# A change to a kernel

A Trainium2 kernel in raw Bass. Each change is traced through the code before it is run; then its result is given, and at the end why.

## The inputs

From the reference program:

~~~python
kernel_name = 'mk_hybrid_d4_jaxref_r8_c36e2b'
~~~

The reference program's inputs, by name, type and shape:

~~~text
L0_attn_a_hidden_states: float32 [2, 1024, 128]
L0_attn_a_Wq: float32 [128, 128]
L0_attn_a_Wk: float32 [128, 128]
L0_attn_a_Wv: float32 [128, 128]
L0_attn_a_Wb: float32 [4, 128]
L0_attn_a_conv_q_w: float32 [128, 4]
L0_attn_a_conv_k_w: float32 [128, 4]
L0_attn_a_conv_v_w: float32 [128, 4]
L0_attn_a_fir_short_filt: float32 [4, 32, 5]
L0_attn_a_fir_long_filt: float32 [4, 32, 64]
L0_attn_a_gate_W1: float32 [128, 144]
L0_attn_a_gate_b1: float32 [128]
L0_attn_a_gate_W2: float32 [4, 128]
L0_attn_a_gate_b2: float32 [4]
L0_attn_a_gate_copy_bias: float32 [4]
L0_attn_a_gate_log_temp: float32 [4]
L0_attn_a_o_norm_w: float32 [32]
L0_attn_a_Wo: float32 [128, 128]
L0_attn_b_W_in: float32 [512, 128]
L0_attn_b_conv_w: float32 [256, 4]
L0_attn_b_conv_b: float32 [256]
L0_attn_b_W_x: float32 [40, 256]
L0_attn_b_W_dt: float32 [256, 8]
L0_attn_b_b_dt: float32 [256]
L0_attn_b_A_log: float32 [256, 16]
L0_attn_b_D: float32 [256]
L0_attn_b_W_out: float32 [128, 256]
L0_ffn_ln_g: float32 [128]
L0_ffn_ln_b: float32 [128]
L0_ffn_abel_w: float32 [128, 128]
L0_ffn_abel_b: float32 [128]
L0_ffn_gate_w_moe: float32 [128, 8]
L0_ffn_gate_b_moe: float32 [8]
L0_ffn_w1: float32 [8, 128, 512]
L0_ffn_b1: float32 [8, 512]
L0_ffn_w2: float32 [8, 512, 128]
L0_ffn_b2: float32 [8, 128]
L0_ffn_gens: float32 [3, 128, 128]
L0_ffn_mix_w: float32 [256, 1]
L0_ffn_mix_b: float32 [1]
L1_attn_a_Wq: float32 [128, 128]
L1_attn_a_Wk: float32 [128, 128]
L1_attn_a_Wv: float32 [128, 128]
L1_attn_a_Wo: float32 [128, 128]
L1_attn_b_w_qk: float32 [128, 128]
L1_attn_b_w_v: float32 [128, 128]
L1_attn_b_w_out: float32 [128, 128]
L1_attn_b_b_out: float32 [128]
L1_attn_b_rotations: float32 [16, 8, 4]
L1_ffn_w1_w: float32 [512, 128]
L1_ffn_w1_s: float32 [512]
L1_ffn_w2_w: float32 [512, 128]
L1_ffn_w2_s: float32 [512]
L1_ffn_h1_w: float32 [512, 512]
L1_ffn_h1_s: float32 [512]
L1_ffn_h2_w: float32 [512, 512]
L1_ffn_h2_s: float32 [512]
L1_ffn_w3_w: float32 [128, 512]
L1_ffn_w3_s: float32 [128]
L2_attn_a_mu0: float32 [128]
L2_attn_a_W_x0: float32 [160, 128]
L2_attn_a_W_x2: float32 [128, 160]
L2_attn_a_x_bias: float32 [5, 128]
L2_attn_a_W_r: float32 [64, 128]
L2_attn_a_W_w1: float32 [64, 128]
L2_attn_a_W_w2: float32 [64, 64]
L2_attn_a_b_w2: float32 [64]
L2_attn_a_W_k: float32 [64, 128]
L2_attn_a_W_v: float32 [128, 128]
L2_attn_a_W_g: float32 [128, 128]
L2_attn_a_bonus: float32 [4, 16]
L2_attn_a_gn_weight: float32 [128]
L2_attn_a_gn_bias: float32 [128]
L2_attn_a_W_o: float32 [128, 128]
L2_attn_b_WQ: float32 [128, 128]
L2_attn_b_WK: float32 [128, 128]
L2_attn_b_WV: float32 [128, 128]
L2_ffn_router_w: float32 [128, 16]
L2_ffn_wg_r: float32 [16, 128, 32]
L2_ffn_wu_r: float32 [16, 128, 32]
L2_ffn_wd_r: float32 [16, 32, 128]
L2_ffn_wg_s: float32 [2, 128, 64]
L2_ffn_wu_s: float32 [2, 128, 64]
L2_ffn_wd_s: float32 [2, 64, 128]
L3_attn_a_queries_weight: float32 [128, 128]
L3_attn_b_Wq: float32 [128, 128]
L3_attn_b_bq: float32 [128]
L3_attn_b_Wk: float32 [128, 128]
L3_attn_b_bk: float32 [128]
L3_attn_b_Wv: float32 [128, 128]
L3_attn_b_bv: float32 [128]
L3_attn_b_Wo: float32 [128, 128]
L3_attn_b_bo: float32 [128]
L3_ffn_Wg: float32 [128, 8]
L3_ffn_W1: float32 [8, 128, 512]
L3_ffn_b1: float32 [8, 512]
L3_ffn_W2: float32 [8, 512, 128]
L3_ffn_b2: float32 [8, 128]
~~~

## The kernel

This version passes the check below. Parts that the changes do not touch are left out, as marked.

~~~python
from contextlib import ExitStack, contextmanager
import numpy as np
import concourse.bass as bass
from concourse import mybir
F32 = mybir.dt.float32
BF16 = mybir.dt.bfloat16
U32 = mybir.dt.uint32
ALU = mybir.AluOpType
ACT = mybir.ActivationFunctionType
AX = mybir.AxisListType
P = 128
D = 128
BATCH = 2
SEQ = 1024
NTOK = BATCH * SEQ
# ... lines 16 to 49 left out
def blk(i, n=BLK):
    return slice(i * n, (i + 1) * n)
# ... lines 52 to 63 left out
    nc, PS = k.nc, k.PS
# ... lines 65 to 68 left out
            def _(pool):
                beside(pool, Link(pool, pool_own))
        @block.tensor
        def _(pe):
            def center(b):
                nc.tensor.matmul(PS[:, b, :], k.center_mat[:, :], src[:, blk(b)], start=True, stop=True).then_inc(centered, 1)
            def variance(b):
                pe.wait_ge(squared, b + 1)
                nc.tensor.matmul(PS[:, 4 + b, :], k.mean_mat[:, :], sq[:, blk(b)], start=True, stop=True).then_inc(var_ready, 1)
            center(0)
            center(1)
            variance(0)
            center(2)
            variance(1)
            center(3)
            variance(2)
            variance(3)
# ... lines 86 to 107 left out
        def _(dve):
            for b in range(NBLK):
                dve.wait_ge(root_done, b + 1)
                nc.vector.tensor_tensor(dst[:, blk(b)], PS[:, b, :], rstd[:, blk(b)], ALU.mult).then_inc(scaled, 1)
def layernorm_twice(k, src, once, twice, gain, shift, beside=None):
    nc, PS = k.nc, k.PS
# ... lines 114 to 118 left out
            def _(pool):
                beside(pool, Link(pool, pool_own))
# ... lines 121 to 204 left out
            def _(pe):
                for t in range(NTILE):
                    mm = nc.tensor.matmul(k.PS[:, 0, t * E:(t + 1) * E], k.XN[:, blk(t, P)], router, start=True, stop=True)
                mm.then_inc(logits_ready, 1)
                pe.wait_ge(oh_done, 1)
                for q in range(kinds):
                    for b in range(NBLK):
                        if q:
                            pe.wait_ge(copied, (q - 1) * NBLK + b + 1)
                        for j in range(BLK // P):
                            mm = nc.tensor.transpose(k.PS[0:E, 1 + b, blk(j, P)], OH[:, q, 4 * b + j, :], k.ident[:, :])
                        mm.then_inc(turned, 1)
            @block.scalar
            def _(act):
                act.wait_ge(shifted, 1)
                if mode == "softmax2":
                    nc.scalar.activation(SC[:, 3, :], SC[:, 0, :], ACT.Sigmoid)
                    nc.scalar.activation(SC[:, 2, :], SC[:, 0, :], ACT.Sigmoid, scale=-1.0).then_inc(exp_done, 1)
                else:
                    nc.scalar.activation(SC[:, 1, :], SC[:, 0, :], ACT.Exp)
                    nc.scalar.activation(EX[:, :, :], EX[:, :, :], ACT.Exp).then_inc(exp_done, 1)
# ... lines 226 to 284 left out
def l3_ffn(k):
    nc, PS, W = k.nc, k.PS, k.W
# ... lines 287 to 289 left out
    with ExitStack() as st:
# ... lines 291 to 328 left out
        with stage(nc, "cleared", "logits_ready", "shifted", "exp_done", "picked", "ranked", "counted", "in_tile", "in_place", "named", "numbered", "found", "placed", "turned", "rows_copied",
# ... lines 330 to 336 left out
            def _(sp):
                for b in range(NBLK):
                    sp.wait_ge(rows_copied, b + 1)
                    sp.dma_start(x_rows[blk(b), :].rearrange("(t p) d -> p t d", p=P), XT[:, TB * b:TB * b + TB, :]).then_inc(rows_stored, 16)
                if fresh:
                    for q in range(2):
                        sp.dma_start(y_rows[blk(q, NTOK), :].rearrange("(t p) d -> p t d", p=P), YG[:, q, :, :]).then_inc(cleared, 16)
                sp.wait_ge(filled, fill_base + 16 * TILES)
                for b in range(NBLK):
                    for q in range(2):
                        sp.dma_start(YG[:, q, TB * b:TB * b + TB, :], y_rows[q * NTOK + b * BLK:q * NTOK + (b + 1) * BLK, :].rearrange("(t p) d -> p t d", p=P)).then_inc(back[b], 16)
            @block.gpsimd
            def _(pool):
# ... lines 350 to 353 left out
                def fill(e):
# ... lines 355 to 537 left out
def expm_product(k):
    nc, PS, g = k.nc, k.PS, k.W["L0_ffn_gens"]
# ... lines 540 to 543 left out
    with ExitStack() as st:
        def sb(n):
            return k.sbuf(st, n, [P, 2, 3, P], F32)
        G2, G4 = sb("ex_g2"), sb("ex_g4")
# ... lines 548 to 589 left out
            def _(act):
                for s in range(2):
                    act.wait_ge(g2_ready, s + 1)
                    nc.scalar.activation(G2[:, s, :, :], triple(s), ACT.Identity).then_inc(g2_copied, 1)
                for s in range(2):
                    act.wait_ge(g4_ready, s + 1)
                    nc.scalar.activation(G4[:, s, :, :], triple(2 + s), ACT.Identity).then_inc(g4_copied, 1)
                for i in range(SQ - 1):
                    act.wait_ge(square_ready, 2 * i + 2)
                    nc.scalar.activation(T[(i + 1) % 2][:, 1, :, :], triple(2 + 2 * i + 1), ACT.Identity).then_inc(square_copied, 1)
# ... lines 600 to 634 left out
def l0_ffn(k):
    nc, PS, W = k.nc, k.PS, k.W
# ... lines 637 to 645 left out
    with ExitStack() as st:
# ... lines 647 to 655 left out
        FIRST, COUNT, FULL = sb("mr_first", [P, E]), sb("mr_count", [P, E]), sb("mr_full", [P, E, NTILE])
# ... lines 657 to 695 left out
        with stage(nc, "logits_ready", "parted", "gated", "picked", "ranked", "counted", "in_tile", "in_place", "named", "numbered", "found", "placed", "stepped", "turned", "rows_copied",
# ... lines 697 to 703 left out
            def _(sp):
                for b in range(NBLK):
                    sp.wait_ge(rows_copied, b + 1)
                    sp.dma_start(x_rows[blk(b), :].rearrange("(t p) d -> p t d", p=P), XT[:, TB * b:TB * b + TB, :]).then_inc(rows_stored, 16)
                sp.wait_ge(filled, fill_base + 16 * TILES)
                for b in range(NBLK):
                    for q in range(2):
                        sp.dma_start(YG[:, q, TB * b:TB * b + TB, :], y_rows[q * NTOK + b * BLK:q * NTOK + (b + 1) * BLK, :].rearrange("(t p) d -> p t d", p=P)).then_inc(back[b], 16)
            @block.gpsimd
            def _(pool):
                def fetch(n):
                    pool.indirect_dma_start(out=XS[:, n, :], out_offset=None, in_=x_rows[:, :], in_offset=bass.IndirectOffsetOnAxis(ap=FROM[:, n:n + 1], axis=0)).then_inc(fetched[n % RINGS], 16)
                def fill(n):
# ... lines 717 to 727 left out
            def _(pe):
# ... lines 729 to 748 left out
                def output(n, step):
# ... lines 750 to 756 left out
                    mm.then_inc(y_ready, 1)
# ... lines 758 to 832 left out
            def _(act):
# ... lines 834 to 848 left out
                for n in range(TILES):
                    step = nc.values_load(STEPS[0:1, 1, n:n + 1], engines=[mybir.EngineType.Activation], min_val=0, max_val=(E - 1) * C, skip_runtime_bounds_check_because=within)
                    if n >= 3:
                        act.wait_ge(y_ready, n - 2)
# ... lines 853 to 868 left out
            def _(dve):
                own = Link(dve, own_d)
                def place(q):
# ... lines 872 to 877 left out
                    nc.vector.tensor_tensor(INTILE[:, q, :, :], NUMBERS[:, :].unsqueeze(1).to_broadcast([P, NTILE, TILES]), TILE[:, q, :].unsqueeze(2).to_broadcast([P, NTILE, TILES]), ALU.is_equal).then_inc(in_tile, 1)
                    own(nc.vector.scalar_tensor_tensor(out=LOW[:, q, :], in0=TILE[:, q, :], scalar=-float(P), in1=SLOT[:, q, :], op0=ALU.mult, op1=ALU.add))
                    for t in range(NTILE):
                        nc.vector.tensor_scalar(INPLACE[:, q, t, :], PLACES[:, :], LOW[:, q, t:t + 1], None, ALU.is_equal).then_inc(in_place, 1)
                        if t == 0:
                            dve.wait_ge(in_tile, q + 1)
                            nc.vector.tensor_tensor(PAYLOAD[:, q, :, 1, :], INTILE[:, q, :, :], NAMES[:, q, :].unsqueeze(2).to_broadcast([P, NTILE, TILES]), ALU.mult).then_inc(numbered, 1)
# ... lines 885 to 894 left out
                for q in range(2):
                    nc.vector.tensor_tensor(OH[:, q, :, :], io, IF[:, q, :].unsqueeze(2).to_broadcast([P, NTILE, E]), ALU.is_equal).then_inc(picked, 1)
# ... lines 897 to 918 left out
                own(nc.vector.tensor_scalar(OVER[:, :], WHOSE[:, :], float(NTOK + P), -float(NTOK), ALU.is_ge, ALU.mult))
# ... lines 920 to 933 left out
                def take(n):
                    step = nc.values_load(STEPS[0:1, 2, n:n + 1], engines=[mybir.EngineType.DVE], min_val=0, max_val=(E - 1) * D, skip_runtime_bounds_check_because=within)
                    dve.wait_ge(y_ready, n + 1)
# ... lines 937 to 985 left out
def l1_ffn(k):
    nc, PS, W = k.nc, k.PS, k.W
    C = 4
    layernorm(k, k.X, k.XN)
    with ExitStack() as st:
# ... lines 991 to 993 left out
        with nc.Fori(0, NTOK - BLK + 1, BLK) as tb:
            with stage(nc, "g_ready", "g_done", "a_done", "h1_ready", "h1_done", "h2_ready", "h2_done", "y_ready", "added") as (block, g_ready, g_done, a_done, h1_ready, h1_done, h2_ready, h2_done, y_ready, added):
                @block.tensor
                def _(pe):
# ... lines 998 to 1015 left out
                    mm.then_inc(y_ready, 1)
                @block.scalar
                def _(act):
                    for c in range(C):
                        act.wait_ge(g_ready, c + 1)
                        nc.scalar.activation(G[:, c, :], PS[:, c, :], ACT.Silu, scale=W["L1_ffn_w1_s"][:, c:c + 1]).then_inc(g_done, 1)
                    for c in range(C):
                        act.wait_ge(h1_ready, c + 1)
                        nc.scalar.activation(HB[:, c, :], PS[:, c, :], ACT.Gelu, scale=W["L1_ffn_h1_s"][:, c:c + 1]).then_inc(h1_done, 1)
                    for c in range(C):
                        act.wait_ge(h2_ready, c + 1)
                        act.wait_ge(a_done, c + 1)
                        nc.scalar.activation(G[:, c, :], PS[:, 4 + c, :], ACT.Gelu, scale=W["L1_ffn_h2_s"][:, c:c + 1]).then_inc(h2_done, 1)
                @block.vector
                def _(dve):
                    for c in range(C):
                        dve.wait_ge(g_done, c + 1)
                        nc.vector.scalar_tensor_tensor(out=HA[:, c, :], in0=PS[:, 4 + c, :], scalar=W["L1_ffn_w2_s"][:, c:c + 1], in1=G[:, c, :], op0=ALU.mult, op1=ALU.mult).then_inc(a_done, 1)
                    dve.wait_ge(y_ready, 1)
                    xb = k.X[:, bass.ds(tb, BLK)]
                    nc.vector.scalar_tensor_tensor(out=xb, in0=PS[:, 0, :], scalar=W["L1_ffn_w3_s"], in1=xb, op0=ALU.mult, op1=ALU.add).then_inc(added, 1)
                    dve.wait_ge(added, 1)
def l2_ffn(k):
    nc, PS, W = k.nc, k.PS, k.W
# ... lines 1040 to 1042 left out
    with ExitStack() as st:
        G = k.sbuf(st, "l2f_G", [P, C + 1, BLK], F32)
        H = k.sbuf(st, "l2f_H", [P, C + 1, BLK], F32)
        with nc.Fori(0, NTOK - BLK + 1, BLK) as tb:
            with stage(nc, "up_ready", "g_done", "h_half", "h_done", "y_ready", "added") as (block, up_ready, g_done, h_half, h_done, y_ready, added):
                @block.tensor
                def _(pe):
# ... lines 1050 to 1064 left out
                    mm.then_inc(y_ready, 1)
                @block.scalar
                def _(act):
                    for c in range(C + 1):
                        act.wait_ge(up_ready, c + 1)
                        nc.scalar.activation(G[:, c, :], PS[:, 3 * (c % 2), :], ACT.Silu).then_inc(g_done, 1)
                @block.vector
                def _(dve):
                    for c in range(C + 1):
                        dve.wait_ge(g_done, c + 1)
                        if c < C:
                            nc.vector.tensor_tensor(G[:, c, :], PS[:, 3 * (c % 2) + 1, :], G[:, c, :], ALU.mult).then_inc(h_half, 1)
                            dve.wait_ge(h_half, c + 1)
                            nc.vector.tensor_tensor(H[:, c, :], PS[:, 3 * (c % 2) + 2, :], G[:, c, :], ALU.mult).then_inc(h_done, 1)
                        else:
                            nc.vector.tensor_tensor(H[:, c, :], PS[:, 3 * (c % 2) + 1, :], G[:, c, :], ALU.mult).then_inc(h_done, 1)
                    dve.wait_ge(y_ready, 1)
                    xb = k.X[:, bass.ds(tb, BLK)]
                    nc.vector.tensor_tensor(xb, PS[:, 6, :], xb, ALU.add).then_inc(added, 1)
                    dve.wait_ge(added, 1)
NEG = -1e30
HG = 4
NT = SEQ // P
def zero_bank(nc, k, bank):
    return nc.tensor.matmul(k.PS[:, bank, :], k.zeros16[:, 0:P], k.zeros16[:, :], start=True, stop=False, skip_group_check=True)
# ... lines 1090 to 1092 left out
def head_attention(k, pre, causal):
    nc, PS, W = k.nc, k.PS, k.W
    HALF = NT // 2
    if causal:
        first = [(i, 0, min(i + 1, HALF) * P) for i in range(NT)] + [(i, BLK, (i + 1) * P) for i in range(HALF, NT)]
        first.sort()
        spans = [(j, j, NT) for j in range(NT)]
    else:
        first = [(i, max(i - 1, 0) * P, min(i + 2, NT) * P) for i in range(NT)]
        spans = [(j, max(j - 1, 0), min(j + 2, NT)) for j in range(NT)]
    second = []
    for h in range(2):
        second += [(h, j, max(lo, HALF * h) * P, min(hi, HALF * h + HALF) * P) for j, lo, hi in spans if lo < HALF * h + HALF and hi > HALF * h]
    G1, G2, NX, UNITS = len(first), len(second), 12, 4 * BATCH
    N1, N2 = HG * G1, HG * G2
# ... lines 1108 to 1113 stand in the diff
    RAW, FULL = (102, 105) if causal else (72, 75)
    with ExitStack() as st:
        def sb(n, shape, dt=F32):
            return k.sbuf(st, n, shape, dt)
        parts = nc.dram_tensor(pre + "parts", (2, 16, 3, 8, NTOK), BF16).ap()
        lows = nc.dram_tensor(pre + "lows", (2, 3, HG, BLK), BF16).ap()
        QX, KX = sb("at_qx", [P, 3, HG, SEQ], BF16), sb("at_kx", [P, 3, HG, SEQ], BF16)
        V1 = sb("at_v", [P, NTILE, 16, 9])
        MP, NM = sb("at_mp", [P, 2, 2, NT, HG]), sb("at_nm", [P, 2, HG, HALF])
        MH, MR = sb("at_mh", [16, 2, 3, P], BF16), sb("at_mr", [16, P])
        RQ = sb("at_rq", [P, 2, HALF, HG])
        ABOVE = sb("at_above", [P, 2, P], BF16)
        if causal:
            SLT = sb("at_slt", [P, 16])
            KROWS = sb("at_krows", [P, SEQ], BF16)
# ... lines 1129 to 1133 left out
        def load(sp, u):
            heads, tokens = slice(HG * (u % 4), HG * (u % 4) + HG), blk(u // 4, SEQ)
            for n in range(3):
                rows = slice(24 * n, 24 * n + 24)
                sp.dma_start(QX[rows, u % 3, :, :], parts[0, heads, :, :, tokens].rearrange("g c d t -> (c d) g t")).then_inc(LOADED[u % 3], 16)
                if causal and n == 0 and u < 3:
                    sp.dma_start(KX[72:96, u, :, :], parts[1, heads, :, :, tokens].rearrange("g c d t -> (c d) g t")).then_inc(LOADED[u], 16)
                for c in range(3):
                    rows = slice(24 * n + 8 * c, 24 * n + 8 * c + 8)
                    sp.dma_start(KX[rows, u % 3, :, :], parts[1, heads, n, :, tokens].rearrange("g d t -> d g t")).then_inc(LOADED[u % 3], 16)
        with ExitStack() as early:
# ... lines 1145 to 1147 left out
            if causal:
# ... lines 1149 to 1151 left out
            def layer_constants(pool, own):
                own(pool.memset(ABOVE[:, :, :], 0.0))
                for n in range(2):
                    sign = 2 * n - 1
                    ins = pool.affine_select(out=ABOVE[:, n, :], in_=ABOVE[:, n, :], compare_op=ALU.is_ge, fill=NEG, base=0, pattern=[[sign, P]], channel_multiplier=-sign)
                own(ins)
                own(pool.memset(V1[:, :, :, 0:1], 1.0))
                if causal:
# ... lines 1160 to 1164 left out
                    own(pool.memset(QX[64:96, :, :, :], 0.0))
                else:
                    own(pool.memset(KX[64:96, :, :, :], 1.0))
            layernorm(k, k.X, k.XN, beside=layer_constants)
            with stage(nc, "proj", "v_proj", "high_done", "rest_done", "mid_done", "low_done", "v_out", "own_d", "rows_known", "rows_started", "rows_made", "slopes_cut", "first_rows") as (
                    block, proj, v_proj, high_done, rest_done, mid_done, low_done, v_out, own_d, rows_known, rows_started, rows_made, slopes_cut, first_rows):
                @block.tensor
                def _(pe):
                    for b in range(NBLK):
                        for side in range(2):
                            m = 2 * b + side
                            if m >= 6:
                                pe.wait_ge(rest_done, m - 5)
                            nc.tensor.matmul(PS[:, m % 6, :], W[pre + ("Wk" if side else "Wq")], k.XN[:, blk(b)], start=True, stop=True).then_inc(proj, 1)
                        if b >= 2:
                            pe.wait_ge(v_out, b - 1)
                        for t in range(HALF):
                            mm = nc.tensor.matmul(PS[:, 6 + b % 2, blk(t, P)], k.XN[:, blk(HALF * b + t, P)], W[pre + "Wv"], start=True, stop=True)
                        mm.then_inc(v_proj, 1)
                @block.scalar
                def _(act):
# ... lines 1186 to 1188 left out
                    for m in range(2 * NBLK):
# ... lines 1190 to 1192 left out
                        nc.scalar.activation(CUT3[:, m % 4, 0, :], PS[:, m % 6, :], ACT.Identity, bias=0.0 if causal else W[pre + ("bk" if m % 2 else "bq")]).then_inc(high_done, 1)
                        if m:
                            mid(m - 1)
                        if causal and m == 2:
# ... lines 1197 to 1200 left out
                def _(dve):
# ... lines 1202 to 1205 left out
                    def rest(m):
# ... lines 1207 to 1209 left out
                        if causal:
# ... lines 1211 to 1213 left out
                    def take_values(b):
# ... lines 1215 to 1217 left out
                        if causal:
                            nc.vector.tensor_copy(out, src).then_inc(v_out, 1)
                        else:
                            bv = W[pre + "bv"].rearrange("p (h d) -> p h d", h=16).unsqueeze(1).to_broadcast([P, HALF, 16, 8])
# ... lines 1222 to 1227 left out
                    def position_rows():
# ... lines 1229 to 1233 left out
                        own(nc.vector.tensor_scalar(SLT[:, :], SH[:, 0, :], RM[:, 3:4], None, ALU.mult))
                        own(nc.vector.scalar_tensor_tensor(out=SLT[:, :], in0=SH[:, 1, :], scalar=RM[:, 4:5], in1=SLT[:, :], op0=ALU.mult, op1=ALU.add))
                        nc.vector.scalar_tensor_tensor(out=SLT[:, :], in0=SH[:, 2, :], scalar=RM[:, 5:6], in1=SLT[:, :], op0=ALU.mult, op1=ALU.add).then_inc(slopes_cut, 1)
                        dve.wait_ge(rows_started, 1)
                        rows = KROWS[96:P, :]
                        nc.vector.scalar_tensor_tensor(out=rows, in0=PLO[96:P, :], scalar=RM[96:P, 1:2], in1=rows, op0=ALU.mult, op1=ALU.add).then_inc(rows_made, 1)
                    for m in range(2 * NBLK):
# ... lines 1241 to 1245 left out
                        if causal and m == 0:
                            row_kinds()
                        if causal and m == 3:
                            position_rows()
                    low(2 * NBLK - 1)
                if causal:
                    @block.gpsimd
                    def _(pool):
                        pool.wait_ge(slopes_cut, 1)
                        pool.wait_ge(rows_made, 1)
                        pool.tensor_copy(QX[96:102, 0, :, :], SLT[96:102, 0:HG].unsqueeze(2).to_broadcast([6, HG, SEQ])).then_inc(first_rows, 1)
                        pool.wait_ge(first_rows, 1)
                @block.sync
                def _(sp):
                    for m in range(2 * NBLK):
# ... lines 1261 to 1265 left out
                            sp.dma_start(parts[m % 2, :, n, :, blk(m // 2)], CUT3[:, m % 4, n, :]).then_inc(STORED[m % 4], 16)
                        if m == 4:
                            for n in range(4):
                                sp.wait_ge(STORED[n], 48)
                            if causal:
                                sp.wait_ge(rows_made, 1)
                                for slot in range(3):
                                    sp.dma_start(KX[96:105, slot, :, :], KROWS[96:105, :].unsqueeze(1).to_broadcast([9, HG, SEQ])).then_inc(PLACED, 16)
                            load(sp, 0)
        def sb(n, shape, dt=F32):
            return k.sbuf(st, n, shape, dt)
# ... lines 1277 to 1285 stand in the diff
                used = {"m": 0, "n": 0, "g": 0, "y": 0}
                def free_misc(kind):
                    if used["m"]:
                        pe.wait_ge(m_split, used["m"])
                    if used["n"]:
                        pe.wait_ge(normed, used["n"])
                    if used["g"]:
                        pe.wait_ge(oc_done, used["g"])
                    if used["y"]:
                        pe.wait_ge(y_added, used["y"])
                    used[kind] += 1
                def score(u, x, g):
                    n = N1 * u + HG * x + g
                    i, c, e = first[x]
                    if x == 0 and g == 0:
                        pe.wait_ge(LOADED[u % 3], 16 * 12 * (u // 3 + 1) + (16 if causal else 0))
                        if causal:
                            pe.wait_ge(PLACED, 48)
                            if u:
                                pe.wait_ge(rows_ready, u)
                    if n >= 3:
                        pe.wait_ge(s_maxed, n - 2)
                    mm = nc.tensor.matmul(PS[:, n % 3, 0:e - c], QX[0:RAW, u % 3, g, blk(i, P)], KX[0:RAW, u % 3, g, c:e], start=True, stop=True)
                    for j in range(c // P, e // P):
                        if j == i if causal else j != i:
                            mm = nc.tensor.matmul(PS[:, n % 3, j * P - c:(j + 1) * P - c], k.identb[:, :], ABOVE[:, 0 if j >= i else 1, :], start=False, stop=True, skip_group_check=True)
                    mm.then_inc(s_ready, 1)
                def score_turned(u, x, g):
                    n = N2 * u + HG * x + g
                    h, j, c, e = second[x]
                    if x == opens[h] and g == 0:
# ... lines 1317 to 1329 stand in the diff
                        zero_bank(nc, k, 6)
                    for g in range(HG):
                        mm = nc.tensor.matmul(PS[32 * g:32 * g + 9, 6, c - BLK * h:e - BLK * h], V1[:, NT * (u // 4) + j, HG * (u % 4) + g, :], PT[:, (G2 * u + x) % SLOTS, g, 0:e - c],
                                              start=False, stop=(x == closes[h]), skip_group_check=True)
                    mm.then_inc(pv_done, 1)
                def turn_maxima(u, h):
                    pe.wait_ge(padded, 2 * u + h + 1)
                    free_misc("m")
                    nc.tensor.transpose(PS[0:16, MISC, 0:P], NM[:, h, :, :].rearrange("p g i -> p (g i)"), k.ident[:, :]).then_inc(m_turned, 1)
                def turn_output(u, h):
                    pe.wait_ge(ot_done, 2 * u + h + 1)
# ... lines 1341 to 1343 left out
                    mm.then_inc(o_turned, 1)
                def gather(b, h):
                    pe.wait_ge(normed, 8 * b + 7 + h)
# ... lines 1347 to 1349 left out
                    mm.then_inc(gathered, 1)
                def project(b, h):
                    free_misc("y")
                    nc.tensor.matmul(PS[:, MISC, :], W[pre + "Wo"], OC[:, h, :], start=True, stop=True).then_inc(y_ready, 1)
                for p in range(UNITS + 2):
                    for x in range(NX):
# ... lines 1356 to 1368 left out
                        for t in range(HG):
                            if p < UNITS and x < G1:
                                score(p, x, t)
                            if 1 <= p <= UNITS and x < G2:
                                score_turned(p - 1, x, t)
                        if 1 <= p <= UNITS and 1 <= x <= G2:
                            values(p - 1, x - 1)
                    if 1 <= p <= UNITS and G2 == NX:
                        values(p - 1, G2 - 1)
            @block.scalar
            def _(act):
                def take_output(u, h):
                    act.wait_ge(pv_done, G2 * u + closes[h] + 1)
                    if u:
                        act.wait_ge(o_turned, 2 * u + h - 1)
                    nc.scalar.activation(OT[:, h, :], PS[:, 6, :], ACT.Identity).then_inc(ot_done, 1)
                def take_gathered(b, h):
                    act.wait_ge(gathered, 2 * b + h + 1)
                    if b:
                        act.wait_ge(y_ready, 2 * b + h - 1)
                    nc.scalar.activation(OC[:, h, :], PS[:, MISC, :], ACT.Identity).then_inc(oc_done, 1)
                for p in range(UNITS + 2):
                    for x in range(NX):
                        if 1 <= p <= UNITS and x < G2:
                            u = p - 1
                            h, j, c, e = second[x]
                            y = G2 * u + x
                            if y >= SLOTS:
                                act.wait_ge(pv_done, y - SLOTS + 1)
                            for t in range(HG):
                                n, g = HG * y + t, t
                                act.wait_ge(st_ready, n + 1)
                                nc.scalar.activation(PT[:, y % SLOTS, g, 0:e - c], PS[:, 3 + n % 3, 0:e - c], ACT.Exp, scale=SCALE).then_inc(exp_done, 1)
                        if 1 <= p <= UNITS and x == closes[0] + 1:
                            take_output(p - 1, 0)
                        if p in (5, 9) and x in (8, 10):
# ... lines 1405 to 1418 stand in the diff
                    sp.wait_ge(m_split, 2 * u + h + 1)
                    sp.dma_start(lows[h].rearrange("c g (i q) -> (g i) c q", q=P), MH[:, h, :, :]).then_inc(LOWS[h], 16)
                    sp.wait_ge(LOWS[h], 16 * (u + 1))
                    sp.dma_start(QX[MROW:MROW + 3, u % 3, :, blk(h)], lows[h]).then_inc(LOWERED[h], 16)
                load(sp, 1)
                for p in range(UNITS + 1):
                    if p:
                        lower(p - 1, 1)
                        if p + 1 < UNITS:
                            if p >= 2:
                                sp.wait_ge(exp_done, N2 * (p - 1))
                            if p == 3:
# ... lines 1431 to 1436 left out
            def _(dve):
                own = Link(dve, own_d)
                def maxima(u, x):
                    i, c, e = first[x]
                    for g in range(HG):
# ... lines 1442 to 1444 left out
                        best = MP[:, u % 2, c // BLK if causal else 0, i, g:g + 1]
                        nc.vector.tensor_reduce(best, sc, AX.X, ALU.max).then_inc(s_maxed, 1)
                def pad(u, h):
# ... lines 1448 to 1450 left out
                    if causal and h:
# ... lines 1452 to 1463 left out
                def normalise(u, h):
                    b, r = u // 4, u % 4
                    dve.wait_ge(o_turned, 2 * u + h + 1)
                    o = PS[:, MISC, :].rearrange("p (t g d) -> p t g d", t=HALF, g=HG)
                    nc.vector.reciprocal(RQ[:, h, :, :], o[:, :, :, 0]).then_inc(rec_done, 1)
                    dve.wait_ge(rec_done, 2 * u + h + 1)
                    out = ON[:, b, HALF * h:HALF * h + HALF, 32 * r:32 * r + 32].rearrange("p t (g d) -> p t g d", g=HG)
                    nc.vector.tensor_tensor(out, o[:, :, :, 1:9], RQ[:, h, :, :].unsqueeze(3).to_broadcast([P, HALF, HG, 8]), ALU.mult).then_inc(normed, 1)
                def add(b, h):
                    dve.wait_ge(y_ready, 2 * b + h + 1)
                    xb = k.X[:, SEQ * b + BLK * h:SEQ * b + BLK * h + BLK]
                    if causal:
                        nc.vector.tensor_tensor(xb, xb, PS[:, MISC, :], ALU.add).then_inc(y_added, 1)
                    else:
                        nc.vector.scalar_tensor_tensor(out=xb, in0=PS[:, MISC, :], scalar=W[pre + "bo"], in1=xb, op0=ALU.add, op1=ALU.add).then_inc(y_added, 1)
# ... lines 1479 to 1498 left out
                dve.wait_ge(y_added, 4)
# ... lines 1500 to 1503 left out
def l2b(k):
    nc, PS, W = k.nc, k.PS, k.W
    with ExitStack() as st:
# ... lines 1507 to 1513 left out
        PT = sb("l2b_pt", [P, NT, P])
        small = sb("l2b_s", [P, 2, 4])
        O, = sb("l2b_o", [P, P]),
        def layer_constants(pool, own):
            own(pool.memset(CM[:, :], 0.0))
            own(pool.affine_select(out=CM[:, :], in_=CM[:, :], compare_op=ALU.is_ge, fill=NEG, base=SEQ - P, pattern=[[-1, SEQ]], channel_multiplier=1))
            own(pool.memset(BIG[:, :], NEG))
        layernorm(k, k.X, k.XN, beside=layer_constants)
        with nc.Fori(0, NTOK - SEQ + 1, SEQ) as tok:
            with stage(nc, "x_copied", "proj", "own_d", "own_a") as (block, x_copied, proj, own_d, own_a):
                @block.scalar
                def _(act):
                    nc.scalar.activation(XB[:, :], k.XN[:, bass.ds(tok, SEQ)], ACT.Identity).then_inc(x_copied, 1)
                    for n in range(2):
                        act.wait_ge(proj, 3 + n)
                        nc.scalar.activation(V[:, blk(n, 4), :], PS[:, 4 + n, :].rearrange("p (a b) -> p a b", b=P), ACT.Identity).then_inc(own_a, 1)
                @block.tensor
                def _(pe):
                    pe.wait_ge(x_copied, 1)
                    for n, w in enumerate(("L2_attn_b_WQ", "L2_attn_b_WK")):
                        for h in range(2):
                            mm = nc.tensor.matmul(PS[:, 2 * n + h, :], W[w], XB[:, blk(h)], start=True, stop=True)
                        mm.then_inc(proj, 1)
                    for n in range(2):
                        for t in range(4):
                            mm = nc.tensor.matmul(PS[:, 4 + n, blk(t, P)], XB[:, blk(4 * n + t, P)], W["L2_attn_b_WV"], start=True, stop=True)
                        mm.then_inc(proj, 1)
                @block.vector
                def _(dve):
                    own = Link(dve, own_d)
                    dve.wait_ge(proj, 1)
                    for h in range(2):
                        own(nc.vector.tensor_scalar(QT[:, blk(h)], PS[:, h, :], 128.0 ** -0.5, None, ALU.mult))
                    dve.wait_ge(proj, 2)
                    for h in range(2):
                        own(nc.vector.tensor_copy(KT[:, blk(h)], PS[:, 2 + h, :]))
            with stage(nc, "scores", "masked", "exp_done", "turned", "pt_done", "o_ready", "o_done", "o_turned", "added", "own_d") as (block, scores, masked, exp_done, turned, pt_done, o_ready, o_done, o_turned, added, own_d):
                score_bank = lambda i: 6 if i % 2 else 0
                @block.tensor
                def _(pe):
# ... lines 1554 to 1560 left out
                    def turn_output(i):
# ... lines 1562 to 1564 left out
                        nc.tensor.transpose(PS[:, 5, 0:P], O[:, :], k.ident[:, :]).then_inc(o_turned, 1)
                    score(0)
                    for i in range(NT):
                        if i + 1 < NT:
                            score(i + 1)
                        pe.wait_ge(exp_done, i + 1)
# ... lines 1571 to 1578 left out
                        for j in range(i + 1):
                            mm = nc.tensor.matmul(PS[:, 4, 0:P], PT[:, j, :], V[:, j, :], start=(j == 0), stop=(j == i))
# ... lines 1581 to 1583 left out
                def _(act):
                    for i in range(NT):
                        w = (i + 1) * P
                        act.wait_ge(masked, i + 1)
                        if i >= 2:
                            act.wait_ge(turned, i - 1)
                            act.wait_ge(o_done, i - 1)
                        nc.scalar.activation(E[:, i % 2, 0:w], Z[:, i % 2, 0:w], ACT.Exp, bias=small[:, i % 2, 1:2], accum_out=small[:, i % 2, 2:3]).then_inc(exp_done, 1)
                @block.vector
                def _(dve):
                    own = Link(dve, own_d)
                    def mask(i):
# ... lines 1596 to 1599 left out
                        if i >= 2:
                            dve.wait_ge(exp_done, i - 1)
# ... lines 1602 to 1609 left out
                    def add(i):
                        dve.wait_ge(o_turned, i + 1)
# ... lines 1612 to 1632 left out
def l3a(k):
    nc, PS, W = k.nc, k.PS, k.W
    with ExitStack() as st:
# ... lines 1636 to 1639 left out
        PT = sb("l3a_pt", [P, 2, 4, 4, P])
# ... lines 1641 to 1657 left out
        with stage(nc, "km_done", "proj", "q_done", "xm_done", "scored", "masked", "summed", "s_done", "out_ready", "added") as (block, km_done, proj, q_done, xm_done, scored, masked, summed, s_done, out_ready, added):
            @block.tensor
            def _(pe):
# ... lines 1661 to 1665 left out
                def scores(c):
# ... lines 1667 to 1670 left out
                    for s in range(4):
                        for g in range(4):
                            rows = slice(32 * g, 32 * g + 32)
# ... lines 1674 to 1680 left out
                def outer(c):
                    nc.tensor.matmul(PS[:, 6, 0:P], XT[:, c % 4, :], XT[:, c % 4, :], start=(c % NT == 0), stop=True, skip_group_check=True).then_inc(summed, 1)
                def values(c):
                    pe.wait_ge(masked, 2 * c + 2)
                    pe.wait_ge(xm_done, c + 1)
                    for s in range(4):
                        for g in range(4):
                            rows = slice(32 * g, 32 * g + 32)
# ... lines 1689 to 1720 left out
            def _(pool):
                for c in range(NTILE):
                    pool.wait_ge(q_done, c + 1)
                    if c >= 4:
                        pool.wait_ge(out_ready, c - 3)
                    pool.tensor_tensor(XM[:, c % 4, :, :], XT[:, c % 4, :].unsqueeze(1).to_broadcast([P, 4, P]), CMASK[:, :, :], ALU.mult).then_inc(xm_done, 1)
            @block.vector
            def _(dve):
                def mask(c):
# ... lines 1730 to 1732 left out
                    for g in (0, 2):
                        sc = PS[:, g:g + 2, :].rearrange("p g (s q) -> p g s q", q=P)
                        nc.vector.tensor_tensor(PT[:, c % 2, g:g + 2, :, :], sc, TRI[:, :].unsqueeze(1).unsqueeze(1).to_broadcast([P, 2, 4, P]), ALU.mult).then_inc(masked, 1)
# ... lines 1736 to 1757 left out
def l0b(k):
    nc, PS, W = k.nc, k.PS, k.W
    NS, R = 16, 8
    ROWS, UNITS = R + 2 * NS, BATCH * NS
    pre = "L0_attn_b_"
    with ExitStack() as st:
# ... lines 1764 to 1786 left out
        with stage(nc, "u_ready", "z_ready", "u_kept", "tapped", "z_done", "conv_done", "uc_done", "x_ready", "x_kept", "dt_ready", "abs_done", "exp_done", "ln_done", "rect_done", "dt_done", "b_stored", "own_a", "own_d") as (
# ... lines 1788 to 1790 left out
            def _(sp):
                for b in range(NBLK):
                    sp.wait_ge(x_kept, b + 1)
                    sp.dma_start(b_rows[:, blk(b)], XD[R:R + NS, blk(b)]).then_inc(b_stored, 16)
                sp.wait_ge(b_stored, 16 * NBLK)
# ... lines 1796 to 1829 left out
            def _(act):
# ... lines 1831 to 1847 left out
                def soften(b):
                    for h in range(2):
                        act.wait_ge(dt_ready, 2 * b + h + 1)
                        if b >= 2:
                            act.wait_ge(exp_done, 2 * (b - 2) + h + 1)
                        nc.scalar.activation(E1[:, b % 2, h, :], PS[:, 4 * (b % 2) + 2 + h, :], ACT.Abs, bias=W[pre + "b_dt"][:, h:h + 1]).then_inc(abs_done, 1)
                    for h in range(2):
# ... lines 1855 to 1857 left out
                        nc.scalar.activation(E2[:, b % 2, h, :], E1[:, b % 2, h, :], ACT.Exp, scale=-1.0).then_inc(exp_done, 1)
                    for h in range(2):
                        act.wait_ge(exp_done, 2 * b + h + 1)
# ... lines 1861 to 1916 left out
            def _(sp):
                for u in range(UNITS):
                    s, n = u // NS, u % NS
                    if u >= 4:
                        sp.wait_ge(bu_done, 2 * (u - 3))
                    sp.dma_start(BS[u % 4], b_rows[n:n + 1, s * SEQ:(s + 1) * SEQ].to_broadcast([P, SEQ])).then_inc(spread[u % 4], 16)
            @block.gpsimd
            def _(pool):
                for u in range(UNITS):
                    pool.wait_ge(spread[u % 4], 16 * (u // 4 + 1))
                    for h in range(2):
                        m = 2 * u + h
                        if m >= 3:
                            pool.wait_ge(scanned, m - 2)
                        pool.tensor_tensor(BU[:, m % 3, :], DU[:, u // NS, h, :], BS[u % 4], ALU.mult).then_inc(bu_done, 1)
# ... lines 1932 to 1963 left out
            def _(act):
                for u in range(UNITS):
                    s, n = u // NS, u % NS
                    for h in range(2):
                        m = 2 * u + h
                        if m:
                            act.wait_ge(scanned, m)
                        nc.scalar.activation(wide(6), DT[:, s, h, :], ACT.Exp, scale=A[:, h, n:n + 1]).then_inc(a_done, 1)
                        if m == 2 * NS:
                            for g in range(2):
                                act.wait_ge(y_added, 2 * NS - 1 + g)
                                nc.scalar.activation(YS[:, g, :], wide(2 * g), ACT.Identity).then_inc(y_kept, 1)
# ... lines 1976 to 2005 left out
    own(pool.affine_select(out=v, in_=v, compare_op=ALU.is_ge, fill=0.0, base=0, pattern=[[-size, P // size], [0, size]], channel_multiplier=1))
    own(pool.affine_select(out=v, in_=v, compare_op=ALU.is_ge, fill=0.0, base=size - 1, pattern=[[size, P // size], [0, size]], channel_multiplier=-1))
def l2a(k):
    nc, PS, W = k.nc, k.PS, k.W
    DK, HEADS, VG = 16, 4, 8
    GROUPS = P // VG
    UNITS, SPREADS = BATCH * GROUPS, BATCH * HEADS
# ... lines 2013 to 2015 left out
    with ExitStack() as st:
# ... lines 2017 to 2023 left out
        def rows(at, n):
            return arena[:, at * BLK:(at + n) * BLK]
# ... lines 2026 to 2057 left out
            def _(sp):
                for b in range(NBLK):
                    sp.wait_ge(p_kept, KINDS * b + V_KEPT)
                    sp.dma_start(v_rows[:, blk(b)], V[:, blk(b)]).then_inc(stored, 16)
                sp.wait_ge(stored, 16 * NBLK)
# ... lines 2063 to 2135 left out
            def _(pool):
                for b in range(NBLK):
                    for i in range(KINDS):
                        pool.wait_ge(mixed, KINDS * b + i + 1)
                        pool.tensor_tensor(XX[:, b % 2, i, :], XX[:, b % 2, i, :], k.XN[:, blk(b)], ALU.add).then_inc(xx_done, 1)
# ... lines 2141 to 2185 left out
            def _(sp):
                for u in range(UNITS):
                    s, j = u // GROUPS, u % GROUPS
                    if u >= 4:
                        sp.wait_ge(kv_done, u - 3)
                    sp.dma_start(VS[u % 4], v_rows[VG * j:VG * j + VG, s * SEQ:(s + 1) * SEQ].unsqueeze(0).to_broadcast([DK, VG, SEQ])).then_inc(spread[u % 4], 16)
            @block.gpsimd
            def _(pool):
                for u in range(UNITS):
                    g = u // PER_HEAD
                    pool.wait_ge(spread[u % 4], 16 * (u // 4 + 1))
                    pool.wait_ge(k_kept, g + 1)
                    if u >= 3:
                        pool.wait_ge(scanned, u - 2)
                    pool.tensor_tensor(KV[u % 3], VS[u % 4], KS[g % 2], ALU.mult).then_inc(kv_done, 1)
# ... lines 2201 to 2341 left out
def l0a(k):
    nc, PS, W = k.nc, k.PS, k.W
# ... lines 2344 to 2347 left out
    PIECE, SLOTS = 4, 4
# ... lines 2349 to 2351 left out
    with ExitStack() as st:
# ... lines 2353 to 2360 left out
        ARENA = sb("dl_arena", [P, 27264])
# ... lines 2362 to 2391 left out
        PT = ARENA[:, 20608:20608 + 4096].rearrange("p (a b c d) -> p a b c d", a=2, b=2, c=2)
# ... lines 2393 to 2578 left out
        def upto(table, u, s):
            pair, second = order(u) // 2, order(u) % 2
            return pair * 2 * sum(table) + 2 * sum(table[:s]) + second * table[s] + table[s]
        with stage(nc, "made", "fixed", "copied", "turned", "window_done", "slot0_in", "slot1_in", "slot2_in", "slot3_in", "ks_ready", "s_done", "o_taken", "fir_ready", "fir_done", "stored0", "stored1", "back_in") as (block, made, fixed, copied, turned, window_done, slot0_in, slot1_in, slot2_in, slot3_in, ks_ready, s_done, o_taken, fir_ready, fir_done, stored0, stored1, back_in):
# ... lines 2583 to 2585 left out
            rows = [slice(32 * h, 32 * h + 32) for h in range(4)]
# ... lines 2587 to 3016 left out
def l1b(k):
    nc, PS, W = k.nc, k.PS, k.W
# ... lines 3019 to 3021 left out
    UNITS, ITEMS, OWN_SLOTS = 2 * BATCH, HG * NT, 4
    MROW = 96
    with ExitStack() as st:
# ... lines 3025 to 3029 left out
        QX, KX = sb("ls_qx", [P, 2, HG, SEQ], BF16), sb("ls_kx", [P, 2, HG, SEQ], BF16)
# ... lines 3031 to 3038 left out
        RQ, base = sb("ls_rq", [P, 2, HALF, HG]), sb("ls_base", [P, 2])
# ... lines 3040 to 3045 left out
        def load(sp, u):
            b, r, s = u // 2, u % 2, u % 2
            tokens = blk(b, SEQ)
            for p, (qp, kp) in enumerate(PAIRS[16]):
                rows = slice(16 * p, 16 * p + 16)
# ... lines 3051 to 3299 left out
        PT = [own_slots[:, n, :] for n in range(OWN_SLOTS)] + [k.XN[:, 0:SEQ], k.XN[:, SEQ:NTOK], k.lnA[:, 0:SEQ], k.lnA[:, SEQ:NTOK]]
        SLOTS = len(PT)
# ... lines 3302 to 3716 left out
    return sum(columns(shape) for shape in group.values())
# ... lines 3718 to 3733 left out
        def _(sp):
            for c in range(LOAD_PARTS):
                part = slice(c * n // LOAD_PARTS, (c + 1) * n // LOAD_PARTS)
                sp.dma_start(k.ffn_place[:, part], k.ins["ffn_" + layer][:, part]).then_inc(k.ffn_loaded, 16)
# ... lines 3738 to 3742 left out
        def _(sp):
            sp.wait_ge(sem, count)
def constants(k, st):
# ... lines 3746 to 3764 left out
        own(pool.affine_select(out=k.identb[:, :], in_=k.identb[:, :], compare_op=ALU.not_equal, fill=1.0, base=0, pattern=[[-1, P]], channel_multiplier=1))
        own(pool.memset(k.head_row[:, :], 0.0))
        own(pool.affine_select(out=k.head_row[:, :], in_=k.head_row[:, :], compare_op=ALU.not_equal, fill=1.0, base=0, pattern=[[-32, 4]], channel_multiplier=1))
    k.more.append(attention_constants)
    k.identb = sb("identb", [P, P], BF16)
    with stage(nc, "own_p") as (block, own_p):
        @block.gpsimd
        def _(pool):
# ... lines 3773 to 3782 left out
            own(pool.affine_select(out=k.sel16[:, :, :].rearrange("e c (q r) -> e c q r", r=32), in_=k.sel16[:, :, :].rearrange("e c (q r) -> e c q r", r=32),
                                   compare_op=ALU.not_equal, fill=1.0, base=0, pattern=[[-4, 4], [-1, 4], [0, 32]], channel_multiplier=1))
# ... lines 3785 to 3799 left out
        k.PS = st.enter_context(nc.psum_tensor("PS", [P, 8, BLK], F32))
# ... lines 3801 to 3810 left out
            def _(sp):
                sp.dma_start(places["L0"][:, :], ins["small_L0"]).then_inc(gens_loaded, 16)
                for b in range(NBLK):
                    sp.dma_start(k.X[:, blk(b)], ins["x"][:, blk(b)]).then_inc(small_loaded, 16)
                for g in SMALL_W:
                    if g != "L0":
                        sp.dma_start(places[g][:, :], ins["small_" + g]).then_inc(small_loaded, 16)
# ... lines 3818 to 3837 left out
            def _(sp):
                for b in range(NBLK):
                    sp.dma_start(out[:, blk(b)], k.X[:, blk(b)]).then_inc(stored, 16)
                sp.wait_ge(stored, 16 * NBLK)
# ... lines 3842 to 3945 left out
~~~

## The check

Each version is built for the chip and then run in the instruction-level simulator with its race detector on. The run must end, and the outputs must be finite and agree with the reference within bounds. A version can fail by a data race, a semaphore race, a deadlock, NaN or inf, wrong values, a read of memory that it has not written, or a refusal by the build. The simulator fills memory that was never written with NaN and refuses most reads of bytes that still belong to an earlier tile.

## Change 1, to the kernel above

~~~diff
--- before.py
+++ after.py
@@ -1108,6 +1108,7 @@
     opens = [min(y for y in range(G2) if second[y][0] == h) for h in range(2)]
     closes = [max(y for y in range(G2) if second[y][0] == h) for h in range(2)]
     cuts = [[i for i in range(NT) if (i == j if causal else abs(i - j) == 1) and c <= i * P < e] for h, j, c, e in second]
+    cut_count = lambda u, x: u * sum(len(c) for c in cuts) + sum(len(c) for c in cuts[:x])
     SLOTS = 3
     SCALE = 8.0 ** -0.5
     MROW = 102 if causal else 72
@@ -1277,9 +1278,9 @@
         PT = sb("at_pt", [P, SLOTS, HG, BLK])
         OT, ON, OC = sb("at_ot", [P, 2, BLK]), sb("at_on", [P, BATCH, NT, P]), sb("at_oc", [P, 2, BLK])
         with stage(nc, "rows_ready", "s_ready", "s_maxed", "padded", "m_turned", "own_d", "m_split", "st_ready", "exp_done", "pv_done",
-                   "ot_done", "o_turned", "rec_done", "normed", "gathered", "oc_done", "y_ready", "y_added") as (
+                   "ot_done", "o_turned", "rec_done", "normed", "gathered", "oc_done", "y_ready", "y_added", "cut_done") as (
                 block, rows_ready, s_ready, s_maxed, padded, m_turned, own_d, m_split, st_ready, exp_done, pv_done,
-                ot_done, o_turned, rec_done, normed, gathered, oc_done, y_ready, y_added):
+                ot_done, o_turned, rec_done, normed, gathered, oc_done, y_ready, y_added, cut_done):
             MISC = 7
             @block.tensor
             def _(pe):
@@ -1317,13 +1318,12 @@
                         pe.wait_ge(LOWERED[h], 16 * (u + 1))
                     if n >= 3:
                         pe.wait_ge(exp_done, n - 2)
-                    mm = nc.tensor.matmul(PS[:, 3 + n % 3, 0:e - c], KX[0:FULL, u % 3, g, blk(j, P)], QX[0:FULL, u % 3, g, c:e], start=True, stop=True)
-                    for i in cuts[x]:
-                        mm = nc.tensor.matmul(PS[:, 3 + n % 3, i * P - c:(i + 1) * P - c], k.identb[:, :], ABOVE[:, 1 if i <= j else 0, :], start=False, stop=True, skip_group_check=True)
-                    mm.then_inc(st_ready, 1)
+                    nc.tensor.matmul(PS[:, 3 + n % 3, 0:e - c], KX[0:FULL, u % 3, g, blk(j, P)], QX[0:FULL, u % 3, g, c:e], start=True, stop=True).then_inc(st_ready, 1)
                 def values(u, x):
                     h, j, c, e = second[x]
                     pe.wait_ge(exp_done, N2 * u + HG * x + HG)
+                    if cuts[x]:
+                        pe.wait_ge(cut_done, cut_count(u, x + 1))
                     if x == opens[h]:
                         if u or h:
                             pe.wait_ge(ot_done, 2 * u + h)
@@ -1405,14 +1405,27 @@
                             take_gathered(p // 9, x // 10)
                     if 1 <= p <= UNITS:
                         take_output(p - 1, 1)
-            if causal:
-                @block.gpsimd
-                def _(pool):
-                    for u in range(1, UNITS):
-                        r = u % 4
-                        if u >= 3:
-                            pool.wait_ge(exp_done, N2 * (u - 2))
-                        pool.tensor_copy(QX[96:102, u % 3, :, :], SLT[96:102, HG * r:HG * r + HG].unsqueeze(2).to_broadcast([6, HG, SEQ])).then_inc(rows_ready, 1)
+            @block.gpsimd
+            def _(pool):
+                def rows(u):
+                    r = u % 4
+                    if u >= 3:
+                        pool.wait_ge(exp_done, N2 * (u - 2))
+                    pool.tensor_copy(QX[96:102, u % 3, :, :], SLT[96:102, HG * r:HG * r + HG].unsqueeze(2).to_broadcast([6, HG, SEQ])).then_inc(rows_ready, 1)
+                def cut(u, x):
+                    h, j, c, e = second[x]
+                    pool.wait_ge(exp_done, N2 * u + HG * x + HG)
+                    for i in cuts[x]:
+                        sign = 1 if i <= j else -1
+                        v = PT[:, (G2 * u + x) % SLOTS, :, i * P - c:(i + 1) * P - c]
+                        pool.affine_select(out=v, in_=v, compare_op=ALU.is_ge, fill=0.0, base=0, pattern=[[0, HG], [sign, P]], channel_multiplier=-sign).then_inc(cut_done, 1)
+                for p in range(UNITS + 1):
+                    if causal and p + 1 < UNITS:
+                        rows(p + 1)
+                    if p:
+                        for x in range(G2):
+                            if cuts[x]:
+                                cut(p - 1, x)
             @block.sync
             def _(sp):
                 def lower(u, h):
~~~

### Trace

1. The hunks, in diff order.
 - Hunk 1 adds `cut_count`, a cumulative count over `cuts`.
 - Hunk 2 adds the semaphore `cut_done` to the stage: one more name in the list and one more in the tuple.
 - Hunk 3 removes the `k.identb` x `ABOVE` mask matmuls from `score_turned` (banks 3 to 5). `st_ready` moves to the single matmul, and `values` gains a wait on `cut_done`.
 - Hunk 4 makes the GpSimd block unconditional. `rows(u)` keeps the `QX[96:102]` copies, and `cut(u, x)` zeroes parts of `PT` in SBUF after the exponential.

2. Do the counts of `cuts` agree on both sides?
 - Causal: `second` has 4 entries for h=0 and 8 for h=1, so G2=12. There is one cut per j at i=j, in the half that holds it: x=0..3 for h=0, and x=8..11 for h=1. The sum is 8 per unit.
 - At u=0, x=0, PE waits for 1. At u=0, x=8 it waits for 5. At u=7, x=11 it waits for 56+8=64, the last increment.
 - Non-causal: G2 is 10, with 14 cuts per unit (7 adjacent pairs in each direction). The last wait is 112.
 - The pool loops p=1..8 over x upward and does one `.then_inc(cut_done, 1)` per i, so each threshold equals everything issued through that x. The counts match.

3. Does the selected triangle equal the old one?
 - Old: `ABOVE[:, 1 if i <= j else 0]`. With n=1 the sign is +1 and a place is kept where col - partition >= 0; with n=0 it is kept where partition - col >= 0.
 - New: sign is 1 for i<=j and -1 otherwise, with `pattern=[[0, HG], [sign, P]]` and `channel_multiplier=-sign`. That is the same predicate, repeated over the four heads.
 - The fill is 0.0, which is what the exponential of a score near -1e30 gives. The columns `i * P - c` onward are the ones the old matmul addressed.
 - For the causal entry (1, 5, 640, 1024) the only i is 5, so columns 0..127. The geometry agrees.

4. Are the `PT` accesses ordered?
 - Scalar writes slot y % 3 in four instructions, each incrementing `exp_done`. Pool waits for `N2 * u + HG * x + HG`: 4 at y=0, 52 at u=1 x=0 (causal N2=48). So all four heads are written before the pool reads.
 - Pool increments `cut_done`. PE waits on it and then multiplies, incrementing `pv_done`. Scalar waits for `pv_done` >= y-2 before writing y's slot.
 - At y=3, slot 0 is rewritten only after values 0, which came after its cut. At the last y, 95, the wait is 93, and values 92 came after cut 92.
 - Entries without a cut have no pool access. Two cuts of one entry touch disjoint columns, and each Q7 core works on its own partitions, so no wait is needed between them. No unordered pair remains here.

5. Can the merged pool queue deadlock?
 - Pool issues rows(1); rows(2), cuts(0); rows(3), cuts(1); and so on up to cuts(7).
 - rows(3) waits for 48 exponentials, all of unit 0. Those finish in PE pass 1, and PE in that pass needs only rows 1 and cuts 0, both ahead of rows(3) in the queue.
 - Middle trip p=4: rows(5) waits for `N2 * 3`, units 0..2, which finish in pass 3. Score 5 begins in pass 5.
 - Last trip with rows, p=6: rows(7) waits for units 0..4, finished in pass 5. At p=8 only cuts(7) remain.
 - PE runs `score_turned(x)` before `values(x-1)`. That turn needs earlier exponentials, which need `pv_done` of earlier values only. There is no cycle.

6. Are the operands and PSUM use legal?
 - `PT` lies in SBUF, float32, so GpSimd may access it. The view is 128 partitions x 4 x 128 with partitions from dim 0.
 - `score_turned` now has one matmul with `start=True, stop=True`, complete by itself. The increment sits on that instruction, which the Trainium skill's PSUM page calls the correct completion signal.
 - `ABOVE` is still read by `score`. `SLT` is used only where `causal` holds. No space is added.

7. What does Scalar exponentiate now that the mask is absent? Formerly masked places held about -1e30. Now `ACT.Exp` with `SCALE` receives the raw future score minus the row maximum.
 - The maximum comes from `score`, which still masks the future, so it does not bound a masked place.
 - In the non-causal form there are no slope rows; the excess is a dot-product difference of 8-wide heads, small unless inputs are large.
 - In the causal form, `QX[96:102]` holds slope pieces (`SLT`, from `SH` and `RM`) and `KX[96:105]` receives `KROWS`, filled in part from `PLO`. RAW=102 and FULL=105 both include those rows, so a linear position term per head enters the score.

8. How large is that term? The definitions of `SH`, `RM` and `PLO` are left out.
 - The names and the six rows suggest slope times key position, exact in bfloat16 pieces. In the diagonal block, query 0 and key 127 then differ by 127 slopes in the positive direction, which the maximum does not cover.
 - Sixteen heads with the usual geometric slopes start at 2^-0.5 = 0.707, giving 89.8 after scaling. Float32 exponentials overflow above 88.72.
 - Distances 126 (89.1) and 127 exceed it, before the dot-product difference; 125 (88.4) lies just below. Sixteen diagonal tiles give many chances. Under those slopes an inf in `PT` is nearly certain.

9. Does that inf survive? `values` reads after `cut_done`, and the cut replaces the place with 0.0, so a true select leaves the output finite. The harm depends on whether an inf in an intermediate result counts. The Trainium skill does not say how such a select treats an inf, nor is the slope's line printed.

10. Weighing.
 - Synchronisation, counts, triangle, queue order and legality all close. The riskiest new access is the pool's in-place write of `PT`, closed by `pe.wait_ge(cut_done, cut_count(u, x + 1))` and `pv_done`.
 - The one open fault is numeric: future scores on the causal diagonal reach the exponential unmasked, with a position bias that the row maximum does not cover, so inf probably appears on the way at the first diagonal block of the steepest head.
 - The forecast leans to that, with a pass as the close alternative if the transient inf is erased unnoticed.

Verdict before the run: it produces NaN or inf (chance of passing: 45 in 100).

### Result

The version produced NaN or inf.

~~~text
NonfiniteError: dt.float32@PS_set+1536:[[4096, 128], [1, 512]]_acted has 4 nonfinite elements, 0.006103515625%
~~~

## Trying a fix

Steps 7 and 8 found it. `PS` offset 1536 is bank 3, and width 512 occurs only in the causal `second`; the 4 nonfinite elements arise at `ACT.Exp`, before `cut`. A constant negative bias suffices: it cancels between the values and the ones column of `V1`.

~~~diff
--- before.py
+++ after.py
@@ -1121,4 +1121,5 @@
         QX, KX = sb("at_qx", [P, 3, HG, SEQ], BF16), sb("at_kx", [P, 3, HG, SEQ], BF16)
         V1 = sb("at_v", [P, NTILE, 16, 9])
+        LIFT = sb("at_lift", [P, 1])
         MP, NM = sb("at_mp", [P, 2, 2, NT, HG]), sb("at_nm", [P, 2, HG, HALF])
         MH, MR = sb("at_mh", [16, 2, 3, P], BF16), sb("at_mr", [16, P])
@@ -1158,4 +1159,5 @@
                 own(ins)
                 own(pool.memset(V1[:, :, :, 0:1], 1.0))
+                own(pool.memset(LIFT[:, :], -32.0))
                 if causal:
                     own(pool.iota(PHI[:, :], [[8, P], [0, 8]], base=0, channel_multiplier=0, allow_small_or_imprecise_dtypes=True))
@@ -1399,5 +1401,5 @@
                                 n, g = HG * y + t, t
                                 act.wait_ge(st_ready, n + 1)
-                                nc.scalar.activation(PT[:, y % SLOTS, g, 0:e - c], PS[:, 3 + n % 3, 0:e - c], ACT.Exp, scale=SCALE).then_inc(exp_done, 1)
+                                nc.scalar.activation(PT[:, y % SLOTS, g, 0:e - c], PS[:, 3 + n % 3, 0:e - c], ACT.Exp, bias=LIFT[:, 0:1], scale=SCALE).then_inc(exp_done, 1)
                         if 1 <= p <= UNITS and x == closes[0] + 1:
                             take_output(p - 1, 0)
~~~

A scaled score near 90 becomes about 58, well below the overflow at 88.7. A permitted maximum gives exp(-32), about 1.3e-14, whose reciprocal is finite, and the division removes the factor; only terms below about exp(-55) of the maximum are lost. `LIFT` is written in the earlier normalisation stage, so no new semaphore is needed. The remaining risks are four more bytes per partition in an unprinted space total and a fault in the pool's select that the abort hid. Chance of passing: 84 in 100.

The patched version failed with a data race.

~~~text
RaceCondition: Serialization hazard (Pool instruction with Q7 core 0 reading SBUF partitions 96-111 then Pool instruction with Q7 core 6 reading SBUF partitions 96-111): the earlier instruction is Pool instruction #319 and engine Pool is only synchronized with Pool instructions through #318 when the current instruction issues; two Q7 cores both reading, or both writing, the same 16 SBUF partitions at the same time can corrupt data and hang the Pool engine (seen on trn2 hardware). Make the Pool engine wait for the earlier instruction's completion before it issues the current one.
Earlier instruction:
I-20972 :  PL TensorCopy out=[dt.bfloat16@at_qx_145_set+1187840:[[12288, 6], [1, 4096]]] in=[dt.float32@at_slt_155_set+1544:[[16, 6], [1, 4], [0, 1024]]]  update:S[rows_ready]++1
Current instruction:
[cut]
~~~

### A second try, on top of the first

The nonfinite elements are no longer reported; a second fault now shows. The message names Pool #319 as the earlier instruction, a `TensorCopy`; Pool is synchronized only through #318. Source offset 1544 is 96 * 16 + 8 and destination offset 1187840 is 96 * 12288 + 2 * 4096, so it is `rows(2)`. The copy starts at partition 96, which gives core 0 partitions 96-111. The current instruction is cut off, but core 6 on 96-111 fits the first `affine_select` over `PT`, which starts at partition 0. `cut` waits for `exp_done` only. Merging both kinds into one queue set this off, and step 5 checked only for deadlock. Pool must await `rows_ready` before the cuts, and also `cut_done` before `rows(u)` from u=3, where the same slip runs the other way.

~~~diff
--- before.py
+++ after.py
@@ -1414,4 +1414,5 @@
                     if u >= 3:
                         pool.wait_ge(exp_done, N2 * (u - 2))
+                        pool.wait_ge(cut_done, cut_count(u - 2, 0))
                     pool.tensor_copy(QX[96:102, u % 3, :, :], SLT[96:102, HG * r:HG * r + HG].unsqueeze(2).to_broadcast([6, HG, SEQ])).then_inc(rows_ready, 1)
                 def cut(u, x):
@@ -1426,4 +1427,6 @@
                         rows(p + 1)
                     if p:
+                        if causal:
+                            pool.wait_ge(rows_ready, min(p + 1, UNITS - 1))
                         for x in range(G2):
                             if cuts[x]:
~~~

At p=1 the wait is for 2 copies, at p=6 and later for 7, the total issued. `rows(3)` waits for 8 cuts and `rows(7)` for 40, exactly those already in the queue. Each wait concerns earlier Pool instructions only, so no cycle can arise. `rows(1)` and `rows(2)` share a start partition and ran so before. The remaining risk is another fault in the later units or a nonfinite value at a head not yet reached. Chance of passing: 86 in 100.

The patched version passed the check.

The pass confirms finite exponentials under `LIFT` for the checked inputs, and an ordered Pool queue; it does not show the steepest slope (the patched version was not run on a chip). That -32 is enough rests on the left-out slope lines and on these inputs: the bias lowers every exponent by a constant and does not make the row maximum bound the unmasked places. Together the tries cure both faults, and the mask stays after the exponential. They give up scores far below the row maximum and the overlap of `rows` copies with cuts on the Pool engine. The race message names a copy followed by a cut. The wait on `cut_done` guards the opposite order, a cut followed by a copy, which no message reported and no run tested alone. The code shows the need: the exponentials of a unit's last entry do not wait for the values of the last two entries, so the wait on `exp_done` in `rows(3)` leaves the last cuts of unit 0 unordered.

## Why change 1 failed

The rule that decides the first fault comes from the check's first message: an activation result must be finite, whatever is overwritten later. Before the change the `k.identb` x `ABOVE` matmul in `score_turned` applied to the turned scores the same mask as `score` applies before the maxima are taken, so `ACT.Exp` met no place that the maximum did not bound.

The second rule is that Q7 cores are counted from the operand's start partition, and two cores must not both read, or both write, the same 16 partitions at once. Program order on Pool does not prevent it; a wait on completion does. Before the change this stage's Pool queue held only the copies that start at partition 96, so each core kept the same partitions.

For a chip the outcome of the first fault is unclear. `cut` with `fill=0.0` would erase the places if the select ignores an inf input, which was not run. The second hazard is real on trn2.

The trace in hindsight. The forecast named the first fault rightly. Step 7 decided it, and the bias that removed the nonfinite values bears it out. Step 8 supplied the size, but rested on the left-out `SH`, `RM` and `PLO` and a guessed slope; 4 nonfinite elements fit it without proving it. The counts of steps 2 and 5 recompute: last waits 64 and 112, `rows(5)` waiting for three units. The result settles step 9's doubt about the check: an inf on the way is refused. How the select treats an inf stays open. The trace missed the second fault. Step 4 ordered the `PT` accesses and compared cuts with cuts, and step 5 looked at the merged queue for deadlock; neither compared the copies' start partition, 96, with the selects' start, 0. Step 4's "No unordered pair remains here" holds for the data in `PT` but not for the cores. Step 10 was therefore false where it said that synchronisation closes and that the one open fault is numeric. The patched version adds that order in both directions.

To carry over. When a mask is moved from before an exponential to after it, check whether the subtracted maximum still bounds the places now left unmasked, counting any position term that grows towards them. When new work joins a Pool queue, compare the start partitions of its instructions with those of the instructions that may still be running. Where different starts put two Q7 cores on the same 16 partitions, both reading or both writing, the later instruction must be ordered after the earlier one's completion. Where the two kinds alternate, check both orders.
